# A change to a kernel

A Trainium2 kernel in Tile for eight cores. Each change is traced through the code before it is run; then its result is given, and at the end why.

## The inputs

From the reference program:

~~~python
kernel_name = 'mk_decoder_preln_d1_seqx_r8_05e152'
~~~

The reference program's inputs, by name, type and shape, before any split over the cores:

~~~text
x: bfloat16 [32, 128, 128]
ctx_1024: bfloat16 [32, 128, 128]
L0_attn_w_qkv: bfloat16 [384, 128]
L0_attn_w_out: bfloat16 [128, 128]
L0_xattn_Wq: bfloat16 [128, 128]
L0_xattn_bq: bfloat16 [128]
L0_xattn_Wk: bfloat16 [128, 128]
L0_xattn_bk: bfloat16 [128]
L0_xattn_Wv: bfloat16 [128, 128]
L0_xattn_bv: bfloat16 [128]
L0_xattn_Wo: bfloat16 [128, 128]
L0_xattn_bo: bfloat16 [128]
L0_ffn_gate_w: bfloat16 [128, 8]
L0_ffn_w1: bfloat16 [8, 128, 512]
L0_ffn_w2: bfloat16 [8, 512, 128]
~~~

## The kernel

This version passes the check below.

~~~python
import contextlib
import numpy as np
import ml_dtypes
import concourse.bass as bass
from concourse import mybir
F32 = mybir.dt.float32
BF = mybir.dt.bfloat16
I32 = mybir.dt.int32
U32 = mybir.dt.uint32
AF = mybir.ActivationFunctionType
ALU = mybir.AluOpType
AX = mybir.AxisListType
ET = mybir.EngineType
NEG = -1.0e30
SCALE = float(1.0 / np.sqrt(8.0))
EPS = 1e-5
REC_LO, REC_HI = 1.0e-25, 1.0e25
def input_shard_spec():
    s = (("core_a", "core_b", "hbm"), None, None)
    return {"x": s, "ctx_1024": s}
def _constants():
    i = np.arange(128)
    ident = np.eye(128, dtype=np.float32)
    j = np.arange(128)
    perm = np.zeros((128, 128), np.float32)
    perm[8 * (j // 8) + (j % 8 + 4) % 8, j] = 1.0
    qq = np.arange(32)[:, None]
    ko = np.arange(64)[None, :]
    d = qq + 32 - ko
    self_gen = np.where((d >= 0) & (d < 32), 0.0, NEG)
    self_first = np.where((d >= 0) & (d < 32) & (ko >= 32), 0.0, NEG)
    w = 15 - d
    cross_gen = np.where((w >= 0) & (w < 16), 0.0, NEG)
    cross_first = np.where((w >= 0) & (w < 16) & (w <= qq), 0.0, NEG)
    def rows(m, r0=0):
        z = np.zeros((128, m.shape[1]), np.float32)
        z[r0:r0 + m.shape[0]] = m
        return z
    mk = [np.tile(np.concatenate([first, gen, gen, gen], axis=1), (4, 1))
          for gen, first in ((self_gen, self_first), (cross_gen, cross_first))]
    e32r = np.tile(np.eye(32), (4, 1))
    vmask = ((i % 32) // 8)[:, None] == np.arange(4)[None, :]
    vm = np.repeat(vmask[:, :, None], 128, axis=2).astype(np.float32).reshape(128, 512)
    ow = np.zeros((128, 160), np.float32)
    ow[:, 32:] = 1.0
    cba = [ident, perm, mk[0], e32r, vm, mk[1], ow]
    inv = 1.0 / 10000.0 ** (np.arange(0, 8, 2, dtype=np.float64) / 8)
    ang = np.arange(128)[None, :] * inv[(i % 4)][:, None]
    sgn = np.where(i % 8 < 4, -1.0, 1.0)[:, None]
    t, j = np.arange(128)[:, None], np.arange(32)[None, :]
    m_self = np.where(j >= 31 - t, 0.0, NEG)
    m_cross = np.where(j[:, :16] <= t, 0.0, NEG)
    iota = np.tile(np.arange(8, dtype=np.float64), (128, 1))
    cf = np.concatenate([np.cos(ang), np.sin(ang) * sgn, iota, m_self, m_cross], axis=1).astype(np.float32)
    bf = ml_dtypes.bfloat16
    return np.concatenate(cba, axis=1).astype(bf), cf
def kernel(tc, ins, outs):
    nc = tc.nc
    cba_np, cf_np = _constants()
    cba_d = nc.inline_tensor(cba_np.view(np.uint8), name="cba").bitcast(BF)
    cf_d = nc.inline_tensor(cf_np, name="cf")
    V, S, G = nc.vector, nc.scalar, nc.gpsimd
    dep = mybir.DependencyInfo(mybir.DependencyClass.NoSync, mybir.DependencyReason.DATA)
    def after(i, j, reason):
        tc.add_manual_dep(i.ins, j.ins.name, dep, reason=reason)
    class InOrder:
        last = None
        def _next(self, i):
            if self.last is not None:
                after(i, self.last, "PE order")
            self.last = i
            return i
        def matmul(self, *a, **k):
            return self._next(nc.tensor.matmul(*a, **k))
        def transpose(self, *a, **k):
            return self._next(nc.tensor.transpose(*a, **k))
    T = InOrder()
    with tc.sbuf_pool(name="sb", bufs=1) as sb, tc.sbuf_pool(name="wk", bufs=3) as wk, \
            tc.sbuf_pool(name="fb", bufs=1) as fb, tc.tile_pool(name="dr", bufs=1, space=bass.MemoryType.DRAM) as dr, \
            tc.psum_pool(name="pX", bufs=1) as pX, tc.psum_pool(name="pS", bufs=2) as pS, \
            tc.psum_pool(name="pM", bufs=3) as pM:
        x = sb.tile([128, 2, 2, 128], BF, name="x")
        wn = sb.tile([128, 8, 128], BF, name="wn")
        cba = sb.tile([128, cba_np.shape[1]], BF, name="cbat")
        cf = sb.tile([128, 312], F32, name="cft")
        ctx = sb.tile([128, 2, 2, 128], BF, name="ctx")
        def load_tokens(eng, t, p, src):
            eng.dma_start(out=t[:, p].rearrange("m q c -> m (q c)"),
                          in_=src[2 * p:2 * p + 2].flatten().rearrange("(m f) -> m f", f=256))
        load_tokens(nc.sync, x, 0, ins["x"])
        load_tokens(nc.sync, x, 1, ins["x"])
        nc.scalar.dma_start(out=wn[:, 0:3, :], in_=ins["L0_attn_w_qkv"].rearrange("(g p) c -> p g c", p=128))
        nc.sync.dma_start(out=cba[:, 0:544], in_=cba_d[:, 0:544])
        nc.sync.dma_start(out=cf[:], in_=cf_d[:, :])
        nc.scalar.dma_start(out=cba[:, 544:], in_=cba_d[:, 544:])
        for p in range(2):
            load_tokens(nc.sync, ctx, p, ins["ctx_1024"])
        for k, nm in enumerate(["L0_attn_w_out", "L0_xattn_Wq", "L0_xattn_Wk", "L0_xattn_Wv", "L0_xattn_Wo"]):
            nc.sync.dma_start(out=wn[:, 3 + k, :], in_=ins[nm][:, :])
        bqk = sb.tile([128, 2], BF, name="bqk")
        nc.sync.dma_start(out=bqk[:, 0:1], in_=ins["L0_xattn_bq"].rearrange("(c o) -> c o", o=1))
        nc.sync.dma_start(out=bqk[:, 1:2], in_=ins["L0_xattn_bk"].rearrange("(c o) -> c o", o=1))
        bvo = sb.tile([128, 4, 128], BF, name="bvo")
        V.memset(bvo[:], 0.0)
        nc.sync.dma_start(out=bvo[0:1, 0, :], in_=ins["L0_xattn_bv"].rearrange("(o c) -> o c", o=1))
        nc.sync.dma_start(out=bvo[0:1, 1, :], in_=ins["L0_xattn_bo"].rearrange("(o c) -> o c", o=1))
        nc.sync.dma_start(out=bvo[0:1, 2, :], in_=ins["L0_xattn_bq"].rearrange("(o c) -> o c", o=1))
        nc.sync.dma_start(out=bvo[0:1, 3, :], in_=ins["L0_xattn_bk"].rearrange("(o c) -> o c", o=1))
        gw = sb.tile([128, 8], BF, name="gw")
        nc.sync.dma_start(out=gw[:], in_=ins["L0_ffn_gate_w"][:, :])
        w1 = sb.tile([128, 8, 512], BF, name="w1")
        w2 = sb.tile([128, 8, 512], BF, name="w2")
        for e0 in range(0, 8, 2):
            nc.sync.dma_start(out=w1[:, e0:e0 + 2, :], in_=ins["L0_ffn_w1"][e0:e0 + 2].rearrange("e c f -> c e f"))
            nc.sync.dma_start(out=w2[:, e0:e0 + 2, :].rearrange("p e (k c) -> p e k c", k=4),
                              in_=ins["L0_ffn_w2"][e0:e0 + 2].rearrange("e (p k) c -> p e k c", k=4))
        def splitter(t):
            o = [0]
            def take(n):
                a = t[:, o[0]:o[0] + n]
                o[0] += n
                return a
            return take
        take = splitter(cba)
        ident, perm = take(128), take(128)
        mk_self = take(256)
        e32 = take(32)
        vm = take(512).rearrange("p (v t) -> p v t", v=4)
        mk_cross = take(256)
        ow = take(160)
        cosT, sinT, iota = cf[:, 0:128], cf[:, 128:256], cf[:, 256:264]
        masks = {32: cf[:, 264:296], 16: cf[:, 296:312]}
        base_e = sb.tile([128, 512], F32, name="base_e")
        mhalf = sb.tile([128, 2], F32, name="mhalf")
        G.memset(mhalf[:], -0.5)
        G.memset(base_e[:], float(np.e))
        bqkf = sb.tile([128, 2], F32, name="bqkf")
        wT = sb.tile([128, 10, 128], BF, name="wT")
        xnT = sb.tile([128, 4, 160], BF, name="xnT")
        xnTs = sb.tile([128, 4, 160], BF, name="xnTs")
        ctxT = sb.tile([128, 4, 160], BF, name="ctxT")
        QKs = sb.tile([128, 4, 2, 160], BF, name="QKs")
        Ks = QKs[:, :, 1, :]
        Kc = sb.tile([128, 4, 160], BF, name="Kc")
        zf = sb.tile([128, 512], BF, name="zf")
        V.memset(zf[:], 0.0)
        for t in (xnTs, QKs[:, :, 1, :], ctxT, Kc):
            V.memset(t[:, :, 0:32], 0.0)
        rstd = [None]
        def behind_rstd(i):
            tc.add_manual_dep(i.ins, rstd[0].ins.name, dep, reason='Pool order')
        Vflat = [sb.tile([128, 2304], BF, name=n) for n in ("Vws", "Vwc")]
        Vws, Vwc = (t[:].rearrange("p (c h a d) -> p c h a d", c=8, h=16, a=2) for t in Vflat)
        def window_consts(k, eng):
            t = (Vws, Vwc)[k]
            i = eng.memset(Vflat[k][:].bitcast(F32), 0.0)
            if eng is G:
                behind_rstd(i)
        window_consts(0, V)
        def window_ones(k):
            t = (Vws, Vwc)[k]
            for a in range(2):
                behind_rstd(G.memset(t[64 * a:64 * a + 64, :, :, a, 8:9], 1.0))
        xfT = sb.tile([128, 2, 256], BF, name="xfT")
        cw = sb.tile([128, 4, 8], F32, name="cw")
        gate_tiles = [(sb.tile([128, 2], F32, name="t%d" % p), sb.tile([128, 2, 2, 8], F32, name="eq%d" % p))
                      for p in range(2)]
        xo = sb.tile([128, 2, 256], BF, name="xo")
        acc = sb.tile([128, 2, 2, 128], F32, name="acc")
        every = sb.tile([128, 2, 8, 256], BF, name="every")
        recs = sb.tile([128, 4, 16, 2], F32, name="recs")
        bad = sb.tile([128, 4, 32], BF, name="bad")
        scr = dr.tile([8, 160, 256], BF, name="scr")
        xres = pX.tile([128, 2, 2, 128], F32, name="xres")
        def wt(shape, dtype, name, bufs=None):
            return wk.tile(shape, dtype, name=name) if bufs is None else wk.tile(shape, dtype, name=name, bufs=bufs)
        def st():
            return pS.tile([128, 2, 512], F32, name="S", tag="S")
        def mt():
            return pM.tile([128, 512], F32, name="m", tag="m")
        def mtb():
            return pM.tile([128, 1024], BF, name="mb", tag="m")
        last_exp = [None]
        def evac(eng, out, in_):
            if eng is S:
                S.copy(out=out, in_=in_)
            else:
                V.tensor_copy(out=out, in_=in_)
        eps_add = []
        def norm_T(src, eng, out):
            s6 = wt([128, 2, 6], F32, name="s6")
            mv = wt([128, 2, 2], F32, name="mv")
            rs = wt([128, 2], F32, name="rs")
            xn = wt([128, 2, 128], BF, name="xn")
            for q in range(2):
                i = V.bn_stats(out=s6[:, q, :], in_=src[:, q, :])
                if len(eps_add) == 1:
                    after(i, eps_add[0], "first pair first")
            for q in range(2):
                V.bn_aggr(out=mv[:, q, :], in_=s6[:, q, :])
            eps_add.append(V.tensor_scalar(out=rs[:], in0=mv[:, :, 1], scalar1=EPS, scalar2=None, op0=ALU.add))
            rstd[0] = G.tensor_tensor(out=rs[:], in0=rs[:], in1=mhalf[:], op=ALU.pow)
            yield "n"
            for q in range(2):
                V.tensor_scalar(out=xn[:, q, :], in0=src[:, q, :], scalar1=mv[:, q, 0:1], scalar2=rs[:, q:q + 1],
                                op0=ALU.subtract, op1=ALU.mult)
            px = mtb()
            for q in range(2):
                T.transpose(px[:, 128 * q:128 * q + 128], xn[:, q, :], ident)
            evac(eng, out, px[:, 0:256] if len(out.shape) == 2 else
                 px[:, 0:256].rearrange("c (q b t) -> c b t q", q=2, b=2))
        def by_time(t, p):
            return t[:, 2 * p:2 * p + 2, 32:160].rearrange("c b (t q) -> c b t q", q=2)
        def s_tile(mk, g):
            S2 = st()
            S2v = S2[:].rearrange("p j (b c x) -> p j c b x", b=2, c=2)
            for c in range(2):
                for j in range(2):
                    R = slice(64 * g + 32 * j, 64 * g + 32 * j + 32)
                    T.matmul(S2v[:, j, c].rearrange("p b (v q) -> p b v q", v=4), lhsT=mk[R, 128 * c:128 * c + 128],
                             rhs=e32[R].unsqueeze(1).unsqueeze(1).to_broadcast([32, 2, 4, 32]),
                             start=(c == 0), stop=False, skip_group_check=True)
            return S2
        def project(p, OT, wo, bias):
            OTv = OT[:].rearrange("d (m q) -> d q m", q=2)
            for q in range(2):
                if bias is not None:
                    T.matmul(xres[:, p, q, :], lhsT=ow[:, 32:160], rhs=bias, start=False, stop=False, skip_group_check=True)
                T.matmul(xres[:, p, q, :], lhsT=OTv[:, q, :], rhs=wo, start=False, stop=True, skip_group_check=True)
        def guard(kind):
            r = recs[:, kind].rearrange("p h a -> p (h a)")
            low = wt([128, 32], BF, name="low")
            V.tensor_scalar(out=low[:], in0=r, scalar1=REC_LO, scalar2=None, op0=ALU.is_lt)
            V.scalar_tensor_tensor(out=bad[:, kind, :], in0=r, scalar=REC_HI, in1=low[:], op0=ALU.is_gt, op1=ALU.max)
        def attention(p, Q, K, Vw, mk, kind, wo, bias, evac_eng):
            P = wt([128, 4, 2, 2, 4, 32], BF, name="P", bufs=2)
            Ss = []
            for g in range(2):
                Ss.append(s_tile(mk, g))
                yield "sm%d" % g
            for bb in range(2):
                for g in range(2):
                    S2 = Ss[g]
                    S2v = S2[:].rearrange("p j (b c v q) -> p j b c v q", b=2, c=2, v=4)
                    for qb in range(4):
                        for j in range(2):
                            R = slice(64 * g + 32 * j, 64 * g + 32 * j + 32)
                            a, c = qb // 2, qb % 2
                            T.matmul(S2v[64 * a:64 * a + 64, j, bb, c], lhsT=K[R, 2 * p + bb, 32 * qb:32 * qb + 64],
                                     rhs=Q[R, bb, :, 32 * qb:32 * qb + 32], start=False, stop=True,
                                     skip_group_check=True)
                    last_exp[0] = S.activation(
                        out=P[:, 2 * g:2 * g + 2, bb].rearrange("p j c v q -> p j (c v q)"),
                        in_=Ss[g][:, :, 256 * bb:256 * bb + 256], func=AF.Exp, scale=SCALE)
                    yield "S%d%d" % (bb, g)
            On = wt([128, 2, 128], BF, name="On")
            Om = mt()
            O = Om[:, 0:288].rearrange("p (h a d) -> p h a d", a=2, d=9)
            for bb in range(2):
                for h in range(16):
                    r, v = h // 4, h % 4
                    for c in range(2):
                        j = 2 * bb + c
                        T.matmul(O[32 * j:32 * j + 32, h], lhsT=P[:, r, bb, c, v, :], rhs=Vw[:, 4 * p + j, h],
                                 start=True, stop=True, skip_group_check=True)
                yield "P%d" % bb
            rec = recs[:, kind]
            V.reciprocal(out=rec, in_=O[:, :, :, 8])
            if kind == 3:
                guard(kind)
            V.tensor_tensor(out=On[:].rearrange("p a (h d) -> p h a d", d=8), in0=O[:, :, :, 0:8],
                            in1=rec.unsqueeze(3).to_broadcast([128, 16, 2, 8]), op=ALU.mult)
            if kind != 3:
                guard(kind)
            yield "on"
            ps = mtb()
            for a in range(2):
                T.transpose(ps[:, 128 * a:128 * a + 128], On[:, a, :], ident)
            OT = wt([128, 256], BF, name="OT")
            evac(evac_eng, OT[:].rearrange("p (b a x) -> p a b x", b=2, a=2), ps[:, 0:256].rearrange("p (a b x) -> p a b x", a=2, b=2))
            yield "TO"
            project(p, OT, wo, bias)
            yield "pr"
        def vwin(p, src, w, bias, Vw):
            pv = mt()
            for bb in range(2):
                for c in range(2):
                    o = pv[:, (2 * bb + c) * 128:(2 * bb + c) * 128 + 128]
                    T.matmul(o, lhsT=src[:, 2 * p + bb, 32 * c:32 * c + 128], rhs=w,
                             start=True, stop=bias is None, skip_group_check=True)
                    if bias is not None:
                        T.matmul(o, lhsT=ow[:, 32 * c:32 * c + 128], rhs=bias, start=False, stop=True, skip_group_check=True)
            for a in range(2):
                S.copy(out=Vw[64 * a:64 * a + 64, 4 * p:4 * p + 4, :, a, 0:8],
                       in_=pv[64 * a:64 * a + 64].rearrange("p (c h d) -> p c h d", c=4, d=8))
        def init_xres():
            T.matmul(xres[:].rearrange("m p q c -> m (p q c)"), lhsT=ident, rhs=x[:].rearrange("m p q c -> m (p q c)"),
                     start=True, stop=False, skip_group_check=True)
        def mask_q(Q, bb, qr):
            V.tensor_tensor(out=Q[:, bb], in0=vm, in1=qr.unsqueeze(1).to_broadcast([128, 4, 128]), op=ALU.mult)
        def self_attn(p):
            yield from norm_T(x[:, p], S, by_time(xnTs, p))
            yield "T"
            pq = [mt(), mt()] if p else st()
            pq = [t[:] for t in pq] if p else [pq[:, j, :] for j in range(2)]
            B = slice(2 * p, 2 * p + 2)
            for j, k in enumerate((0, 1, 2, 3)):
                T.matmul(pq[j // 2][:, (j % 2) * 256:(j % 2) * 256 + 256], lhsT=wT[:, k, :], rhs=xnTs[:, B, 32:160],
                         start=True, stop=True)
            yield "proj"
            Q = wt([128, 2, 4, 128], BF, name="Q", bufs=2)
            ts = {}
            def turn(j, bb):
                ts[j, bb] = t = wt([128, 2, 128], BF, name="t%d%d" % (j, bb), bufs=2)
                V.tensor_tensor(out=t[:], in0=pq[j].rearrange("p (k b t) -> p b k t", k=2, b=2)[:, bb],
                                in1=(cosT, sinT)[j].unsqueeze(1).to_broadcast([128, 2, 128]), op=ALU.mult)
            def mask(bb):
                V.tensor_tensor(out=QKs[:, 2 * p + bb, :, 32:160], in0=ts[0, bb][:], in1=ts[1, bb][:], op=ALU.add)
                mask_q(Q, bb, QKs[:, 2 * p + bb, 0, 32:160])
            if p == 0:
                for bb in range(2):
                    turn(0, bb)
                    turn(1, bb)
                    mask(bb)
            else:
                for j in range(2):
                    turn(j, 0)
                    turn(j, 1)
                mask(0)
                mask(1)
            yield "rot"
            yield from attention(p, Q, Ks, Vws, mk_self, p, wT[:, 5, :], None, V)
        def cross_attn(p, evac_eng):
            yield from norm_T(xres[:, p], evac_eng, by_time(xnT, p))
            yield "T"
            pq = mt()
            B = slice(2 * p, 2 * p + 2)
            T.matmul(pq[:, 0:256], lhsT=wT[:, 6, :], rhs=xnT[:, B, 32:160], start=True, stop=True)
            qr = wt([128, 2, 128], BF, name="qr")
            S.activation(out=qr[:], in_=pq[:, 0:256].rearrange("p (b t) -> p b t", b=2), func=AF.Identity,
                         bias=bqkf[:, 0:1], scale=1.0)
            Q = wt([128, 2, 4, 128], BF, name="Q", bufs=2)
            for bb in range(2):
                mask_q(Q, bb, qr[:, bb, :])
            yield "q"
            yield from attention(p, Q, Kc, Vwc, mk_cross, 2 + p, wT[:, 9, :], bvo[:, 1, :], evac_eng)
        def gate_top2(p):
            pg = mt()
            t, eq = gate_tiles[p]
            m8 = wt([128, 2, 8], F32, name="m8")
            ix = wt([128, 2, 8], U32, name="ix")
            df = wt([128, 2], F32, name="df")
            for q in range(2):
                T.matmul(pg[:, q * 8:q * 8 + 8], lhsT=xfT[:, p, q * 128:q * 128 + 128], rhs=gw[:], start=True, stop=True)
            for q in range(2):
                V.max(out=m8[:, q, :], in_=pg[:, q * 8:q * 8 + 8])
            V.tensor_tensor(out=df[:], in0=m8[:, :, 1], in1=m8[:, :, 0], op=ALU.subtract)
            for q in range(2):
                V.max_index(out=ix[:, q, :], in_max=m8[:, q, :], in_values=pg[:, q * 8:q * 8 + 8])
            V.tensor_tensor(out=eq[:], in0=iota.unsqueeze(1).unsqueeze(1).to_broadcast([128, 2, 2, 8]),
                            in1=ix[:, :, 0:2].unsqueeze(3).to_broadcast([128, 2, 2, 8]), op=ALU.is_equal)
            G.tensor_tensor(out=t[:], in0=base_e[:, 0:2], in1=df[:], op=ALU.pow)
        def gate_weights(p):
            t, eq = gate_tiles[p]
            s1 = wt([128, 2], F32, name="s1")
            c12 = wt([128, 2, 2], F32, name="c12")
            u = wt([128, 2, 2, 8], F32, name="u")
            V.tensor_scalar(out=s1[:], in0=t[:], scalar1=1.0, scalar2=None, op0=ALU.add)
            V.reciprocal(out=c12[:, :, 0], in_=s1[:])
            V.tensor_tensor(out=c12[:, :, 1], in0=t[:], in1=c12[:, :, 0], op=ALU.mult)
            V.tensor_tensor(out=u[:], in0=eq[:], in1=c12[:].unsqueeze(3).to_broadcast([128, 2, 2, 8]), op=ALU.mult)
            V.tensor_tensor(out=cw[:, 2 * p:2 * p + 2, :], in0=u[:, :, 0], in1=u[:, :, 1], op=ALU.add)
        def ffn_in(p, eng):
            yield from norm_T(xres[:, p], eng, xfT[:, p, :])
            yield "T"
            gate_top2(p)
            yield "top"
            V.tensor_copy(out=acc[:, p], in_=xres[:, p])
            gate_weights(p)
            yield "gate"
        def layer(p, last=S):
            yield from self_attn(p)
            yield from cross_attn(p, last)
            yield from ffn_in(p, last)
        def qkv_weights():
            pw = mtb()
            for k, (s, idm) in enumerate([(0, ident), (1, ident), (0, perm), (1, perm), (2, ident)]):
                T.transpose(pw[:, k * 128:k * 128 + 128], wn[:, s, :], idm)
            S.copy(out=wT[:, 0:5, :].rearrange("p k c -> p (k c)"), in_=pw[:, 0:640])
        def rest_of_weights():
            pw2 = mtb()
            for k in range(5):
                T.transpose(pw2[:, k * 128:k * 128 + 128], wn[:, 3 + k, :], ident)
            S.copy(out=wT[:, 5:10, :].rearrange("p k c -> p (k c)"), in_=pw2[:, 0:640])
        def context_kv(p):
            pc = mtb()
            for q in range(2):
                T.transpose(pc[:, q * 128:q * 128 + 128], ctx[:, p, q, :], ident)
            S.copy(out=by_time(ctxT, p), in_=pc[:, 0:256].rearrange("c (q b t) -> c b t q", q=2, b=2))
            yield "T"
            B = slice(2 * p, 2 * p + 2)
            pk = mt()
            T.matmul(pk[:, 0:256], lhsT=wT[:, 7, :], rhs=ctxT[:, B, 32:160], start=True, stop=True)
            S.activation(out=Kc[:, B, 32:160], in_=pk[:, 0:256].rearrange("p (b t) -> p b t", b=2), func=AF.Identity,
                         bias=bqkf[:, 1:2], scale=1.0)
            yield "K"
            vwin(p, ctxT, wT[:, 8, :], bvo[:, 0, :], Vwc)
            yield "V"
        def go(g, *labels):
            for label in labels:
                y = next(g)
                assert y == label, (y, label)
        def finish_gens(*gens):
            for g in gens:
                for _ in g:
                    pass
        steps = [(p, e) for p in range(2) for e in range(8)]
        Hs, hTs = {}, {}
        def up(i, H=None, ks=range(4)):
            p, e = steps[i]
            if H is None:
                H = st()
            Hs[i] = H
            Hv = H[:].rearrange("p j (k t) -> p (j k) t", k=2)
            w1v = w1[:, e, :].rearrange("p (f k) -> p k f", k=4)
            for k in ks:
                T.matmul(Hv[:, k, :], lhsT=w1v[:, k, :], rhs=xfT[:, p, :], start=True, stop=True)
        def act(i, hT=None):
            if hT is None:
                hT = wt([128, 4, 256], BF, name="hT", bufs=6)
            hTs[i] = hT
            return S.activation(out=hT[:], in_=Hs[i][:].rearrange("p j (k t) -> p (j k) t", k=2), func=AF.Gelu)
        def down(i):
            p, e = steps[i]
            hT = hTs[i]
            Y = mt()
            Yv = Y[:, 0:256].rearrange("p (b c) -> p b c", b=2)
            for q in range(2):
                for k in range(4):
                    T.matmul(Yv[:, q, :], lhsT=hT[:, k, q * 128:q * 128 + 128], rhs=w2[:, e, k * 128:k * 128 + 128],
                             start=(k == 0), stop=(k == 3))
            for q in range(2):
                src = acc[:, p, q, :]
                dst = xo[:, p, 128 * q:128 * q + 128] if e == 7 else acc[:, p, q, :]
                V.scalar_tensor_tensor(out=dst, in0=Yv[:, q, :], scalar=cw[:, 2 * p + q, e:e + 1], in1=src,
                                       op0=ALU.mult, op1=ALU.add)
        def send(p):
            ev = every[:, p]
            with tc.collective(replica_groups=[list(range(8))], shared_outs=[ev], sems=1) as cc:
                (recv,) = cc.sems
                cc.remote_dma_broadcast_einops(ev, xo[:, p, :], remote_sem=recv, repeat="R p f -> S p R f")
                cc.wait_inc(recv, 16, acquire=[ev])
            o = outs[0].rearrange("(r p b) (t q) c -> p (b t) r (q c)", p=2, b=2, q=2)
            nc.sync.dma_start(out=o[p], in_=ev)
        with contextlib.nullcontext():
            A, B = layer(0), layer(1, V)
            C0, C1 = context_kv(0), context_kv(1)
            f = mt()
            for _ in range(8):
                T.matmul(f[:], lhsT=zf[:, 0:128], rhs=zf[:], start=True, stop=True)
            go(A, "n")
            qkv_weights()
            go(B, "n")
            init_xres()
            go(A, "T")
            go(B, "T")
            go(A, "proj")
            vwin(0, xnTs, wT[:, 4, :], None, Vws)
            go(B, "proj")
            rest_of_weights()
            window_ones(0)
            window_consts(1, G)
            window_ones(1)
            behind_rstd(G.tensor_copy(out=bqkf[:], in_=bqk[:]))
            go(A, "rot", "sm0", "sm1", "S00", "S01", "S10", "S11", "P0")
            go(B, "rot", "sm0")
            vwin(1, xnTs, wT[:, 4, :], None, Vws)
            go(A, "P1")
            go(B, "sm1", "S00", "S01")
            go(A, "on")
            go(C0, "T")
            go(A, "TO")
            go(B, "S10", "S11", "P0")
            go(A, "pr", "n")
            go(C0, "K")
            go(B, "P1", "on")
            go(C0, "V")
            go(A, "T")
            go(B, "TO", "pr", "n")
            go(A, "q", "sm0", "sm1")
            go(C1, "T", "K")
            go(A, "S00", "S01", "S10", "S11")
            go(C1, "V")
            go(B, "T")
            go(A, "P0", "P1")
            go(B, "q", "sm0", "sm1")
            go(A, "on")
            go(B, "S00", "S01")
            go(A, "TO")
            go(B, "S10", "S11")
            go(A, "pr", "n")
            go(B, "P0", "P1", "on")
            go(A, "T")
            NB = 2
            pf = mt()
            H = st()
            up(0, H, (0, 1))
            T.matmul(pf[0:1, 0:128], lhsT=ow[:, 32:33], rhs=bad[:].rearrange("p k x -> p (k x)"), start=True, stop=True)
            flag = wt([1, 1], I32, name="flag", bufs=1)
            V.tensor_reduce(out=flag[:], in_=pf[0:1, 0:128], axis=AX.X, op=ALU.max)
            up(0, H, (2, 3))
            go(B, "TO")
            go(A, "top")
            up(1)
            go(B, "pr")
            for i in range(NB):
                g = act(i)
                if i == 0:
                    tc.add_manual_dep(g.ins, last_exp[0].ins.name, dep, reason="keep the table sets apart")
        def exact_attention(k, W, qn, kv, out):
            nc.sync.dma_start(out=scr[k, 0:32, :], in_=zf[0:32, 0:256])
            nc.sync.dma_start(out=scr[k, 32:160, :], in_=kv[:])
            KV = fb.tile([128, 32, 256], BF, name="KV")
            pr = fb.tile([128, 32, 128], F32, name="pr")
            sx = fb.tile([128, 32, 16], F32, name="sx")
            mx = fb.tile([128, 16], F32, name="mx")
            o = fb.tile([128, 128], F32, name="o")
            src = scr[k, 33 - W:33 - W + 128, :]
            nc.sync.dma_start(out=KV[:, 0:W, :], in_=bass.AP(src.tensor, src.offset, [[256, 128], [256, W], [1, 256]]))
            p4 = pr[:, 0:W, :].rearrange("p w (h d) -> p w h d", d=8)
            sw = sx[:, 0:W, :]
            V.tensor_tensor(out=pr[:, 0:W, :], in0=KV[:, 0:W, 0:128], in1=qn.unsqueeze(1).to_broadcast([128, W, 128]), op=ALU.mult)
            V.tensor_reduce(out=sw, in_=p4, axis=AX.X, op=ALU.add)
            V.scalar_tensor_tensor(out=sw, in0=sw, scalar=SCALE, in1=masks[W].unsqueeze(2).to_broadcast([128, W, 16]),
                                   op0=ALU.mult, op1=ALU.add)
            V.tensor_reduce(out=mx[:], in_=sw.rearrange("p w h -> p h w"), axis=AX.X, op=ALU.max)
            V.tensor_tensor(out=sw, in0=sw, in1=mx[:].unsqueeze(1).to_broadcast([128, W, 16]), op=ALU.subtract)
            G.tensor_tensor(out=sw, in0=base_e[:, 0:W * 16].rearrange("p (w h) -> p w h", h=16), in1=sw, op=ALU.pow)
            V.tensor_reduce(out=mx[:], in_=sw.rearrange("p w h -> p h w"), axis=AX.X, op=ALU.add)
            V.reciprocal(out=mx[:], in_=mx[:])
            V.tensor_tensor(out=p4, in0=KV[:, 0:W, 128:256].rearrange("p w (h d) -> p w h d", d=8),
                            in1=sw.unsqueeze(3).to_broadcast([128, W, 16, 8]), op=ALU.mult)
            V.tensor_reduce(out=o[:], in_=pr[:, 0:W, :].rearrange("p w c -> p c w"), axis=AX.X, op=ALU.add)
            V.tensor_tensor(out=out.rearrange("p (h d) -> p h d", d=8), in0=o[:].rearrange("p (h d) -> p h d", d=8),
                            in1=mx[:].unsqueeze(2).to_broadcast([128, 16, 8]), op=ALU.mult)
        def exact_project(p, Ox, wo, bias):
            ps = mtb()
            for bb in range(2):
                T.transpose(ps[:, 128 * bb:128 * bb + 128], Ox[:, bb, :], ident)
            OT = wt([128, 256], BF, name="OT")
            V.tensor_copy(out=OT[:], in_=ps[:, 0:256])
            project(p, OT, wo, bias)
        def exact_pair(p):
            Ox = fb.tile([128, 2, 128], BF, name="Ox")
            for bb in range(2):
                b = 2 * p + bb
                qn = fb.tile([128, 128], F32, name="qn")
                kv = fb.tile([128, 256], BF, name="kv")
                tp, pv = mtb(), mt()
                for k in range(2):
                    T.transpose(tp[:, 128 * k:128 * k + 128], QKs[:, b, k, 32:160], ident)
                T.matmul(pv[:, 0:128], lhsT=xnTs[:, b, 32:160], rhs=wT[:, 4, :], start=True, stop=True)
                V.tensor_copy(out=qn[:], in_=tp[:, 0:128])
                V.tensor_copy(out=kv[:, 0:128], in_=tp[:, 128:256])
                V.tensor_copy(out=kv[:, 128:256], in_=pv[:, 0:128])
                exact_attention(b, 32, qn[:], kv, Ox[:, bb, :])
            exact_project(p, Ox, wT[:, 5, :], None)
            finish_gens(norm_T(xres[:, p], V, by_time(xnT, p)))
            for bb in range(2):
                b = 2 * p + bb
                qn = fb.tile([128, 128], F32, name="qn")
                kv = fb.tile([128, 256], BF, name="kv")
                pm = mt()
                for k, (src, w, bias) in enumerate(((xnT, 6, 2), (ctxT, 7, 3), (ctxT, 8, 0))):
                    o = pm[:, 128 * k:128 * k + 128]
                    T.matmul(o, lhsT=src[:, b, 32:160], rhs=wT[:, w, :], start=True, stop=False, skip_group_check=True)
                    T.matmul(o, lhsT=ow[:, 32:160], rhs=bvo[:, bias, :], start=False, stop=True, skip_group_check=True)
                V.tensor_copy(out=qn[:], in_=pm[:, 0:128])
                V.tensor_copy(out=kv[:], in_=pm[:, 128:384])
                exact_attention(4 + b, 16, qn[:], kv, Ox[:, bb, :])
            exact_project(p, Ox, wT[:, 9, :], bvo[:, 1, :])
        T.last = None
        unsafe = nc.values_load(flag[0:1, 0:1], min_val=0, max_val=256)
        with tc.If(unsafe != 0):
            init_xres()
            for p in range(2):
                exact_pair(p)
            finish_gens(norm_T(xres[:, 0], V, xfT[:, 0, :]))
            gate_top2(0)
            for i in range(NB):
                up(i)
                act(i, hTs[i])
        T.last = None
        with contextlib.nullcontext():
            go(A, "gate")
            down(0)
            go(B, "n")
            for i in range(NB, 16):
                up(i)
                act(i)
                down(i - 1)
                if i == 3:
                    go(B, "T")
                if i == 5:
                    go(B, "top", "gate")
                if i == 9:
                    send(0)
            down(15)
            send(1)
~~~

## The check

Each version is built for the chip and then run in the instruction-level simulator with its race detector on. The run must end, and the outputs must be finite and agree with the reference within bounds. A version can fail by a data race, a semaphore race, a deadlock, NaN or inf, wrong values, a read of memory that it has not written, or a refusal by the build. The simulator fills memory that was never written with NaN and refuses most reads of bytes that still belong to an earlier tile. Tile gives a tile its slot at its first write; tiles of one tag take their slots in the order in which the code first writes them, while other ready work may be reordered; a deadlock over slots is found when the kernel is built.

## Change 1, to the kernel above

~~~diff
--- before.py
+++ after.py
@@ -204,6 +204,7 @@
             for q in range(2):
                 V.tensor_scalar(out=xn[:, q, :], in0=src[:, q, :], scalar1=mv[:, q, 0:1], scalar2=rs[:, q:q + 1],
                                 op0=ALU.subtract, op1=ALU.mult)
+            yield "x"
             px = mtb()
             for q in range(2):
                 T.transpose(px[:, 128 * q:128 * q + 128], xn[:, q, :], ident)
@@ -230,8 +231,14 @@
         def guard(kind):
             r = recs[:, kind].rearrange("p h a -> p (h a)")
             low = wt([128, 32], BF, name="low")
-            V.tensor_scalar(out=low[:], in0=r, scalar1=REC_LO, scalar2=None, op0=ALU.is_lt)
-            V.scalar_tensor_tensor(out=bad[:, kind, :], in0=r, scalar=REC_HI, in1=low[:], op0=ALU.is_gt, op1=ALU.max)
+            if kind == 3:
+                V.tensor_scalar(out=low[:], in0=r, scalar1=REC_LO, scalar2=None, op0=ALU.is_lt)
+                V.scalar_tensor_tensor(out=bad[:, kind, :], in0=r, scalar=REC_HI, in1=low[:], op0=ALU.is_gt, op1=ALU.max)
+            else:
+                high = wt([128, 32], BF, name="high")
+                G.tensor_scalar(out=low[:], in0=r, scalar1=REC_LO, scalar2=None, op0=ALU.is_lt)
+                G.tensor_scalar(out=high[:], in0=r, scalar1=REC_HI, scalar2=None, op0=ALU.is_gt)
+                G.tensor_tensor(out=bad[:, kind, :], in0=low[:], in1=high[:], op=ALU.max)
         def attention(p, Q, K, Vw, mk, kind, wo, bias, evac_eng):
             P = wt([128, 4, 2, 2, 4, 32], BF, name="P", bufs=2)
             Ss = []
@@ -277,7 +284,7 @@
             for a in range(2):
                 T.transpose(ps[:, 128 * a:128 * a + 128], On[:, a, :], ident)
             OT = wt([128, 256], BF, name="OT")
-            evac(evac_eng, OT[:].rearrange("p (b a x) -> p a b x", b=2, a=2), ps[:, 0:256].rearrange("p (a b x) -> p a b x", a=2, b=2))
+            evac(V, OT[:].rearrange("p (b a x) -> p a b x", b=2, a=2), ps[:, 0:256].rearrange("p (a b x) -> p a b x", a=2, b=2))
             yield "TO"
             project(p, OT, wo, bias)
             yield "pr"
@@ -290,9 +297,11 @@
                              start=True, stop=bias is None, skip_group_check=True)
                     if bias is not None:
                         T.matmul(o, lhsT=ow[:, 32 * c:32 * c + 128], rhs=bias, start=False, stop=True, skip_group_check=True)
-            for a in range(2):
-                S.copy(out=Vw[64 * a:64 * a + 64, 4 * p:4 * p + 4, :, a, 0:8],
-                       in_=pv[64 * a:64 * a + 64].rearrange("p (c h d) -> p c h d", c=4, d=8))
+            def out(engines):
+                for a, eng in enumerate(engines):
+                    evac(eng, Vw[64 * a:64 * a + 64, 4 * p:4 * p + 4, :, a, 0:8],
+                         pv[64 * a:64 * a + 64].rearrange("p (c h d) -> p c h d", c=4, d=8))
+            return out
         def init_xres():
             T.matmul(xres[:].rearrange("m p q c -> m (p q c)"), lhsT=ident, rhs=x[:].rearrange("m p q c -> m (p q c)"),
                      start=True, stop=False, skip_group_check=True)
@@ -388,24 +397,26 @@
                 T.transpose(pw[:, k * 128:k * 128 + 128], wn[:, s, :], idm)
             S.copy(out=wT[:, 0:5, :].rearrange("p k c -> p (k c)"), in_=pw[:, 0:640])
         def rest_of_weights():
-            pw2 = mtb()
+            pw2 = pS.tile([128, 2048], BF, name="Sb", tag="S")
             for k in range(5):
                 T.transpose(pw2[:, k * 128:k * 128 + 128], wn[:, 3 + k, :], ident)
             S.copy(out=wT[:, 5:10, :].rearrange("p k c -> p (k c)"), in_=pw2[:, 0:640])
+            for p in range(2):
+                for q in range(2):
+                    o = 1024 + 256 * p + 128 * q
+                    T.transpose(pw2[:, o:o + 128], ctx[:, p, q, :], ident)
+                S.copy(out=by_time(ctxT, p), in_=pw2[:, 1024 + 256 * p:1280 + 256 * p].rearrange("c (q b t) -> c b t q", q=2, b=2))
         def context_kv(p):
-            pc = mtb()
-            for q in range(2):
-                T.transpose(pc[:, q * 128:q * 128 + 128], ctx[:, p, q, :], ident)
-            S.copy(out=by_time(ctxT, p), in_=pc[:, 0:256].rearrange("c (q b t) -> c b t q", q=2, b=2))
-            yield "T"
             B = slice(2 * p, 2 * p + 2)
             pk = mt()
             T.matmul(pk[:, 0:256], lhsT=wT[:, 7, :], rhs=ctxT[:, B, 32:160], start=True, stop=True)
             S.activation(out=Kc[:, B, 32:160], in_=pk[:, 0:256].rearrange("p (b t) -> p b t", b=2), func=AF.Identity,
                          bias=bqkf[:, 1:2], scale=1.0)
             yield "K"
-            vwin(p, ctxT, wT[:, 8, :], bvo[:, 0, :], Vwc)
+            out = vwin(p, ctxT, wT[:, 8, :], bvo[:, 0, :], Vwc)
             yield "V"
+            out((S, S))
+            yield "VE"
         def go(g, *labels):
             for label in labels:
                 y = next(g)
@@ -460,13 +471,15 @@
                 T.matmul(f[:], lhsT=zf[:, 0:128], rhs=zf[:], start=True, stop=True)
             go(A, "n")
             qkv_weights()
-            go(B, "n")
+            go(A, "x")
+            go(B, "n", "x")
             init_xres()
             go(A, "T")
             go(B, "T")
             go(A, "proj")
-            vwin(0, xnTs, wT[:, 4, :], None, Vws)
+            vw = vwin(0, xnTs, wT[:, 4, :], None, Vws)
             go(B, "proj")
+            vw((S, S))
             rest_of_weights()
             window_ones(0)
             window_consts(1, G)
@@ -474,33 +487,36 @@
             behind_rstd(G.tensor_copy(out=bqkf[:], in_=bqk[:]))
             go(A, "rot", "sm0", "sm1", "S00", "S01", "S10", "S11", "P0")
             go(B, "rot", "sm0")
-            vwin(1, xnTs, wT[:, 4, :], None, Vws)
+            vw = vwin(1, xnTs, wT[:, 4, :], None, Vws)
+            vw((S, V))
             go(A, "P1")
             go(B, "sm1", "S00", "S01")
-            go(A, "on")
-            go(C0, "T")
-            go(A, "TO")
-            go(B, "S10", "S11", "P0")
+            go(A, "on", "TO")
+            go(B, "S10")
             go(A, "pr", "n")
+            go(B, "S11", "P0")
             go(C0, "K")
             go(B, "P1", "on")
-            go(C0, "V")
+            go(C0, "V", "VE")
+            go(A, "x")
+            go(B, "TO")
             go(A, "T")
-            go(B, "TO", "pr", "n")
+            go(B, "pr", "n")
             go(A, "q", "sm0", "sm1")
-            go(C1, "T", "K")
+            go(C1, "K", "V")
             go(A, "S00", "S01", "S10", "S11")
-            go(C1, "V")
-            go(B, "T")
-            go(A, "P0", "P1")
-            go(B, "q", "sm0", "sm1")
-            go(A, "on")
+            go(C1, "VE")
+            go(B, "x", "T")
+            go(A, "P0")
+            go(B, "q")
+            go(A, "P1")
+            go(B, "sm0", "sm1")
+            go(A, "on", "TO")
             go(B, "S00", "S01")
-            go(A, "TO")
+            go(A, "pr", "n")
             go(B, "S10", "S11")
-            go(A, "pr", "n")
             go(B, "P0", "P1", "on")
-            go(A, "T")
+            go(A, "x", "T")
             NB = 2
             pf = mt()
             H = st()
@@ -593,15 +609,15 @@
         T.last = None
         with contextlib.nullcontext():
             go(A, "gate")
+            go(B, "n", "x")
             down(0)
-            go(B, "n")
             for i in range(NB, 16):
                 up(i)
                 act(i)
                 down(i - 1)
                 if i == 3:
                     go(B, "T")
-                if i == 5:
+                if i == 4:
                     go(B, "top", "gate")
                 if i == 9:
                     send(0)
~~~

### Trace

1. The hunks, in order.
 - `norm_T`: a new `yield "x"` between the writes of `xn` (wk, 3 slots) and `px = mtb()` (PSUM tag "m", 3 slots).
 - `guard`: kinds 0 to 2 move from V to G, with a new wk tile `high` [128,32] BF.
 - `attention`: the `OT` evacuation is always on V.
 - `vwin`: returns a closure `out(engines)`; the copies from `pv` come later.
 - `rest_of_weights`: `pw2` moves to tag "S" as [128,2048] BF and takes in the context transposes.
 - `context_kv`: loses its transposes and label "T", gains "VE".
 - Schedule: `x`, `K`, `V`, `VE` calls are moved; B's last "n","x" precede `down(0)`; "top","gate" run at i == 4.

2. Do the labels still match the asserts in `go`? One layer gives n, x, T, proj, rot, sm0, sm1, S00, S01, S10, S11, P0, P1, on, TO, pr, then n, x, T, q, sm0 … pr, then n, x, T, top, gate.
 - A is called with n / x / T / proj / rot…P0 / P1 / on,TO / pr,n / x / T / q,sm0,sm1 / S00…S11 / P0 / P1 / on,TO / pr,n / x,T / top / gate.
 - B: n,x / T / proj / rot,sm0 / sm1,S00,S01 / S10 / S11,P0 / P1,on / TO / pr,n / x,T / q / sm0,sm1 / S00,S01 / S10,S11 / P0,P1,on / TO / pr / n,x / T / top,gate.
 - C0: K / V,VE. C1: K,V / VE.
 All match. `finish_gens(norm_T(...))` runs whatever labels there are.

3. `xn` lives longer now. At the start A's and B's `xn` are both written before either transpose: two of three slots. Later A's cross `xn` is written at `go(A, "x")` and read at `go(A, "T")`, with no other writer between. After the If, B's is written before `down(0)` and read at i == 3, again alone. No slot is short.
 Does `xn` see a stale `xres`? A's cross "x" follows A's "pr", and B's "pr", which writes `xres[:, 1]`, comes after A's "T". Both halves share one bank, which Tile serializes for two engines within one tensor. The last B "n","x" stay after the If, so a fallback recomputation of `xres` is still what they read.

4. `G.tensor_scalar(out=low[:], in0=r, ...)`: `r` is a view of `recs`, an SBUF tile, and `low`, `high`, `bad` are SBUF, so the Trainium skill's rule on the PSUM page that GpSimd cannot touch PSUM is kept. Who writes `r`? `V.reciprocal(out=rec, ...)` precedes `guard(kind)` in code for every kind, so G waits on it through Tile.
 G reads `low` and `high` straight after writing them. The partitions are identical (all 128, free-dimension work), so each Q7 core reads its own output, and Tile tracks the dependency as well.
 Value: for a reciprocal of 0.2, is_lt gives 0, is_gt gives 0, max 0; for 1e30, is_gt gives 1. This equals the old formula, `max(r > HI, low)`.
 `bad` is read by the `pf` matmul after the guards of kinds 0, 1, 2 (G) and 3 (V), which cover all four slices. The tag `low` is used four times over 3 slots: kind 3 takes kind 0's, whose last reader is G's max, long before. `high` costs 3 small slots. The comparison ops on Pool are not ruled out by the Trainium skill, but it does not list them either; a small build risk stays open here.

5. `evac(V, OT...)`: a PSUM-to-SBUF V copy, a form the self layers already issue. Only the engine differs, for A's cross layer.

6. `vwin`: `evac(eng, Vw[64a:64a+64, 4p:4p+4, :, a, 0:8], pv[...])` has shapes [64,4,16,8] on both sides. For `(S, V)`, S reads partitions 0–63 and V 64–127 of one bank: quadrants 0–1 against 2–3. The Trainium skill's PSUM page says different quadrants of one bank run clean, and Tile serializes the pair in any case.
 Is every closure called before its reader? `vw((S, S))` for p=0 runs before A's P0, the first reader of `Vws`; `vw((S, V))` runs before B's P0; C0's VE runs before A's cross P0; C1's VE before B's cross P0.
 The zero base: `window_consts(0, V)` precedes the first copy to `Vws`, and `window_consts(1, G)` precedes both VE steps. The ones in column 8 do not overlap 0:8.

7. `pw2`: 2048 BF × 2 B = 4096 B, equal to [128,2,512] F32, so the slot size stays at two banks. Weights fill bytes 0–1279 of the first bank; context transposes start at element 1024, byte 2048, the second bank, up to 2048+1024 B. Each transpose is 256 B inside one bank. Transposes of 2-byte elements overwrite, with even counts and unit step, so every element lands at its own address.
 For p=0 S reads the second bank, then p=1 transposes write it: one tensor, serialized by Tile. Their data are separate (1024:1280 and 1280:1536). PSUM in total: 1 + 2×2 + 3 = 8 banks.
 `ctxT`'s columns 32:160 are now written there for both p, before C0's K. `ctx` is DMA-loaded earlier, and nothing in that load waits on PE. `bqkf` is written by G before the first "K".

8. Could tag "S" deadlock? First writes: S1 A `pq`, S2 `pw2`, S3 and S4 A sm0/sm1, S5 and S6 B sm0/sm1, S7 and S8 A cross, S9 and S10 B cross, S11 and S12 `up(0)`, `up(1)`.
 S3 needs S1, whose readers are A's "rot", before sm0. S4 needs S2, whose three S copies are already issued and depend only on PE and loads. S5 needs A's S10 exp, S6 A's S11: both before. S7 and S8 need B's S10 and S11, both before A's "q". S9 and S10 need A's cross S10, S11: before B's "sm0","sm1". S11 and S12 need B's S10, S11: before. No cycle.

9. Tag "m", three slots: f, pw, px(A), px(B), pv(0), then B's two `pq`. At the tightest point pv(0) is unread while both `pq` are written: exactly three live, and px(A) and px(B) have had their evacuations. Next is A's Om, which needs pv(0)'s copies; `vw((S, S))` precedes it in code and depends on nothing later.
 B's "rot" frees both `pq` before pv(1). Then ps(A), Om(B), pk0, pv0, ps(B), px(A), pq(A), pk1, pv1. pv1 is held over A's S steps, where no tile of tag "m" is first written; VE follows before px(B). Then Om(A) and pq(B) are both live, ps(A), Om(B), px(A), pf, ps(B), pg. Never above three, and each reader precedes the write that needs its slot. Does the PE chain close a loop? Every chained PE instruction waits only on earlier code. No.

10. Tail: at i == 3 px(B) follows `down(2)`; at i == 4 pg follows `down(3)`. `xfT[:, 1]` and `cw[:, 2:4]` are first used by steps 8 and later, and `acc[:, 1]` is copied at "gate". `last_exp[0]` is still B's S11, the last exp traced, so the Gelu dependency points to the right one.

11. Weighing. The riskiest new accesses are `pw2` in tag "S" and the delayed `pv` copies; the first closes by A's "rot" and the three S copies preceding `sm0`/`sm1`, the second by `vw((S, S))` standing before A's P0. No race is left, since each new cross-engine access lies on a Tile tile. What remains is whether Pool accepts the comparisons. The forecast is a pass.

Verdict before the run: it passes the check (chance of passing: 86 in 100).

### Result

The version was refused by the build.

~~~text
AssertionError: tensor_tensor on nc.gpsimd: max with in0 dt.bfloat16, in1 dt.bfloat16 and out dt.bfloat16 has no Pool-engine datapath: with a floating-point out the Pool engine runs only pow, or add, subtract and mult on floating-point inputs (neuron-cc: NCC_IBIR766 "the Pool engine only supports pow/add/subtract/mult for float TensorTensor", or NCC_IXCG966 / NCC_IXCG083 when in0 is a 32- or 64-bit integer); use nc.vector.tensor_tensor
~~~

## Trying a fix

The message refuses `nc.gpsimd`'s `tensor_tensor` with `max`, `in0` and `in1` bfloat16 and `out` bfloat16. Only one printed line has that form: `G.tensor_tensor(out=bad[:, kind, :], in0=low[:], in1=high[:], op=ALU.max)`, which the change added to `guard` for kinds 0 to 2. `low`, `high` and `bad` are all BF. With a floating-point output Pool runs only pow, add, subtract and mult there. Step 4 doubted the comparisons instead, yet both stand before this line and were not the ones refused. The repair has to join two 0/1 flags with a permitted operation. A reciprocal cannot be below `REC_LO` and above `REC_HI` at once, so `add` equals `max`, and the guard stays on Pool. The other `G.tensor_tensor` calls use `pow`.

~~~diff
--- before.py
+++ after.py
@@ -239,5 +239,5 @@
                 G.tensor_scalar(out=low[:], in0=r, scalar1=REC_LO, scalar2=None, op0=ALU.is_lt)
                 G.tensor_scalar(out=high[:], in0=r, scalar1=REC_HI, scalar2=None, op0=ALU.is_gt)
-                G.tensor_tensor(out=bad[:, kind, :], in0=low[:], in1=high[:], op=ALU.max)
+                G.tensor_tensor(out=bad[:, kind, :], in0=low[:], in1=high[:], op=ALU.add)
         def attention(p, Q, K, Vw, mk, kind, wo, bias, evac_eng):
             P = wt([128, 4, 2, 2, 4, 32], BF, name="P", bufs=2)
~~~

`add` on floating-point inputs is on the message's own list, and 0+0, 0+1 and 1+0 are exact in bfloat16, so `bad` and the `pf` sum keep their values. No tile, slot or dependency is added. The refusal may have hidden a later fault: a build check of the Pool comparisons, or a slot or race fault in the moved schedule. A recount of tags "S" and "m" finds every reader before the write that reuses its slot, so a pass is likely. Chance of passing: 88 in 100.

The patched version passed the check.

The run confirms that the build accepts `add` in this place, and that the moved guards, copies and schedule meet the check together; the patched version was not run on a chip. The patch cures the fault. It adds no order and gives up nothing of the change, since the guards of kinds 0 to 2 stay on Pool. No other place needs mending. The hunks were run only together, so none is proven alone.

## Why change 1 failed

The rule that decides comes from the message and goes by operation and dtype: Pool's `tensor_tensor` with a floating-point result has a short list of operations, and the maximum is not on it. Before the change the maximum was `op1` of a `V.scalar_tensor_tensor`, on the Vector engine, where that limit does not apply. No slot, semaphore or ordering is involved. The first call to reach the line is likely kind 0, from A's self attention at `go(A, "on", "TO")`.

On a chip. The build refuses this version, so no program exists and nothing reaches a chip.

The trace in hindsight. Step 4 failed. It checked memory space, core ownership and the value of `max`, then left the comparison ops on Pool as a small build risk. It named the wrong instructions: the comparisons in `G.tensor_scalar` stand unchanged in the patched version, which passed, and the refused operation is the `op=ALU.max` that the step had just evaluated as arithmetic. Step 11 repeated the misplacement with "whether Pool accepts the comparisons".

What was assumed, without a check, is that `max`, legal on V, is legal on G as a `tensor_tensor` on BF tiles. The printed code gave a hint: every older `G.tensor_tensor` uses `ALU.pow`, and each max stands on V. Someone holding the builder's Pool op list could refuse the line from its op and the BF tiles alone.

Step 10 has a slip that plays no part in the refusal: `xfT[:, 1]` is first read not by steps 8 and later but by the `pg` matmuls of `gate_top2(1)` at i == 4, which still come after its write at i == 3. Recounted, the slot arithmetic of steps 8 and 9 keeps its conclusion, and the patched version, which differs in one op, passed with that schedule.

To carry over. When an elementwise instruction moves from the Vector engine to GpSimd, check its op together with its form and dtypes: a `tensor_tensor` with a floating-point out is accepted there only for pow, or add, subtract and mult on floating-point inputs, so a max of 0/1 flags into a bfloat16 tile is refused.
